# A change to a kernel

A Trainium2 kernel in raw Bass. Each change is traced through the code before it is run; then its result is given, and at the end why.

## The inputs

From the reference program:

~~~python
kernel_name = 'mk_xattn_ffn_d1_seqx_r4_265f0b'
~~~

The reference program's inputs, by name, type and shape:

~~~text
x: float32 [8, 112, 512]
ctx_512: float32 [8, 375, 128]
L0_xattn_Wq: float32 [512, 512]
L0_xattn_Wkv_expand: float32 [1024, 128]
L0_xattn_Wout: float32 [512, 512]
L0_ffn_gate_weight: float32 [8, 512]
L0_ffn_gate_up_weights: float32 [8, 704, 512]
L0_ffn_down_weights: float32 [8, 512, 352]
L0_ffn_shared_gate_up: float32 [1408, 512]
L0_ffn_shared_down: float32 [512, 704]
~~~

## The kernel

This version passes the check below. Parts that the changes do not touch are left out, as marked.

~~~python
import numpy as np
import concourse.bass as bass
from concourse import mybir
from concourse.alu_op_type import AluOpType as ALU
ACT = mybir.ActivationFunctionType
F32 = mybir.dt.float32
U32 = mybir.dt.uint32
I32 = mybir.dt.int32
F32R = mybir.dt.float32r
AX = mybir.AxisListType
P = 128
LN_EPS = 1e-5
MASKED = -3.0e38
class SbufMap:
    def __init__(self, nc):
        self.nc = nc
        self.at = -(-nc.sbuf_base // 32) * 32
    def region(self, nbytes):
        start, self.at = self.at, self.at + -(-nbytes // 32) * 32
        assert self.at <= self.nc.sbuf_usable_end, self.at
        return start
    def tensor(self, name, shape, dtype=F32):
        return self.inside([self.region(4 * int(np.prod(shape[1:]))), None], name, shape, dtype)
    def inside(self, cursor, name, shape, dtype=F32):
        nbytes = -(-4 * int(np.prod(shape[1:])) // 32) * 32
        t = self.nc.alloc_sbuf_tensor_at(name, shape, dtype, offset=cursor[0])
        cursor[0] += nbytes
        assert cursor[1] is None or cursor[0] <= cursor[1], name
        return t
def build(nc, x, ctxT, wqT, wkvT, woT, gateT, guT, dnT, sguT, sdnT, out):
    NB, SQ, H = x.shape
    L = ctxT.shape[0]
    C = H // P
    HD = 32
    NH = H // HD
    R = P // HD
    E = guT.shape[0]
    F = dnT.shape[1]
    FS = sdnT.shape[0]
    T = NB * SQ
    TOPK = 2
    NT = (TOPK * T + E * (P - 1)) // P
    BLK = 4
    NBLK = NB // BLK
    W = BLK * SQ
    NX = T // P
    XB = (BLK, NX - BLK)
    X0 = (0, BLK)
    XC = tuple(slice(X0[t] * P, (X0[t] + XB[t]) * P) for t in range(NBLK))
    WX = tuple(n * P for n in XB)
    RING = 2 * P
    assert NX * P == T and NX == 7
    FK = [(k, min(P, F - k)) for k in range(0, F, P)]
    FSK = [(k, min(P, FS - k)) for k in range(0, FS, P)]
    NJ = len(FSK)
    SCALE = float(np.float32(1.0) / np.sqrt(np.float32(HD)))
    assert L == P and NT == 21 and NB == 8 and R == 4
    m = SbufMap(nc)
    GU, DN = C * 2 * F, len(FK) * H
# ... lines 60 to 68 left out
    def loaded_and_split(cursor, name, shape):
        at = cursor[0]
        raw = m.inside(cursor, name, shape)
        lo = nc.alloc_sbuf_tensor_at(name + "_lo", shape, F32R, offset=at)
        return raw, (m.inside(cursor, name + "_hi", shape, F32R), lo)
    w_gate, w_gate2 = loaded_and_split(small, "w_gate", [P, C, E])
# ... lines 75 to 86 left out
    SD_BUF = (0, 1, 2, 0, 2, 1)
# ... lines 88 to 93 left out
    w_o, w_o2 = loaded_and_split(att, "w_o", [P, C, H])
    ctx, ctx2 = loaded_and_split(att, "ctx", [P, NB, SQ])
    mask = m.inside(att, "mask", [SQ, C, SQ])
# ... lines 97 to 100 left out
    qT = m.inside(att, "qT", [P, C, T])
    kT = [m.inside(att, f"kT{i}", [P, C, W]) for i in range(NBLK)]
    v_sb = m.inside(att, "v_sb", [SQ, H])
    score_at = [sg_end, shared_end - 2 * 4 * 2 * H]
    RP = 2
# ... lines 106 to 112 left out
    x2T = (nc.alloc_sbuf_tensor_at("x2T_hi", [P, C, T], F32R, offset=x2T_at),
           nc.alloc_sbuf_tensor_at("x2T_lo", [P, C, T], F32R, offset=wq_at))
    keep = [att[0], wq_at]
    keep_from = keep[0]
    XW = H + 8
# ... lines 118 to 155 left out
    before = sb("before", [P, NX + 1, E])
# ... lines 157 to 171 left out
    bank = [nc.alloc_psum_tensor(f"bank{i}", [P, 512], F32) for i in range(8)]
    S = bank[0:4]
    A, B, CC, D = bank[4:8]
    xs_dram = nc.dram_tensor("xs_dram", [NT * P, XW], F32, kind="Internal")
    def ring_parts(b):
        at = b * SQ % RING
        first = min(SQ, RING - at)
        parts = [(slice(at, at + first), slice(0, first))]
        if first < SQ:
            parts.append((slice(0, SQ - first), slice(first, SQ)))
        return parts
    names = (
        "x0 x0b xrest wq wkv wo wgate ctx0 ctx1 wsg0 wsg1 wsd0 wsd1 wsd2 we we_late "
        "const zt sel zero "
        "ctx_hi ctx_lo wkv_hi wkv_lo wkv_lo2 wq_hi wq_lo wq_lo2 wo_hi wo_lo wg_hi wg_lo wsg_hi wsg_lo wsd_hi wsd_lo "
        "bs1 st1 rs1a rs1b xn T1 xnT_hi xnT_lo Q QT K KT V Vs "
        "pmask S ms mask exp rr prob prob3 PT probT O oT_hi oT_lo "
        "op x1 bs2 st2 rs2a rs2b x2n T2 x2T_hi x2T_lo "
        "lgT lgs lg rt rtc lexp trip rank rk pos scat1 w2 scat2 tok ysum0 dest "
        "sg ssil sact sact_hi sact_lo sdn sres "
        "xin Tx xs_hi xs_lo gu_hi gu_lo dn_hi dn_lo eg esil eact Ta aT_hi aT_lo aT edn_split edn ey yst").split()
    s = {n: nc.alloc_semaphore(f"s_{n}") for n in names}
    with nc.Block() as block:
        @block.sync
        def _(sp):
            tiles_of = lambda dram, n0, n1: dram[n0 * P:n1 * P, :].rearrange("(n p) d -> p n d", p=P)
            x_rows = x.rearrange("b q d -> (b q) d")
            def load_ctx(k):
                at = slice(k * BLK, (k + 1) * BLK)
                sp.dma_start(ctx[:, at, :], ctxT[:, at, 0:SQ]).then_inc(s[f"ctx{k}"], 16)
            load_ctx(0)
            sp.dma_start(xres[:, 0, :], x_rows[0:P, :]).then_inc(s["x0"], 16)
            sp.dma_start(w_kv[:, :], wkvT).then_inc(s["wkv"], 16)
            sp.dma_start(xres[:, 1:BLK, :], tiles_of(x_rows, 1, BLK)).then_inc(s["x0b"], 16)
            sp.dma_start(w_q[:, :, :], wqT.rearrange("(c p) d -> p c d", p=P)).then_inc(s["wq"], 16)
            sp.dma_start(xres[:, BLK:NX, :], tiles_of(x_rows, BLK, NX)).then_inc(s["xrest"], 16)
            load_ctx(1)
            sp.dma_start(w_o[:, :, :], woT.rearrange("(c p) d -> p c d", p=P)).then_inc(s["wo"], 16)
            sp.dma_start(w_gate[:, :, :], gateT).then_inc(s["wgate"], 16)
            def load_sg(j):
                k, w = FSK[j]
                for n in range(2):
                    sp.dma_start(w_sg[j % 2][:, :, n * w:(n + 1) * w], sguT[:, :, n * FS + k:n * FS + k + w])\
                        .then_inc(s[f"wsg{j % 2}"], 16)
            def load_sd(j):
                k, w = FSK[j]
                sp.dma_start(w_sd[SD_BUF[j]][0:w, :], sdnT[k:k + w, :]).then_inc(s[f"wsd{SD_BUF[j]}"], 16)
            for j in range(2):
                load_sg(j)
                load_sd(j)
            sp.wait_ge(s["zt"], 2)
            sp.dma_start(xs_dram[:, :].rearrange("(n p) d -> p n d", p=P),
                         no_row[:, :].unsqueeze(1).to_broadcast([P, NT, XW])).then_inc(s["zero"], 16)
            sp.dma_start(out[T:T + P, :], no_row[:, 0:H]).then_inc(s["ysum0"], 16)
            def load_gu(e, sem):
                sp.dma_start(w_gu[:, e * GU:(e + 1) * GU], guT[e].rearrange("p c f -> p (c f)")).then_inc(sem, 16)
            def load_dn(e, sem):
                k2 = F // P * P
                at = w_dn[:, e * DN:(e + 1) * DN].rearrange("p (k d) -> p k d", d=H)
                sp.dma_start(at[:, 0:k2 // P, :],
                             dnT[e, 0:k2, :].rearrange("(k p) d -> p k d", p=P)).then_inc(sem, 16)
                sp.dma_start(at[0:F - k2, k2 // P, :], dnT[e, k2:F, :]).then_inc(sem, 16)
            sp.wait_ge(s["op"], NX)
            def next_sg(j):
                sp.wait_ge(s["sg"], NBLK * (j - 1))
                load_sg(j)
            def next_sd(j):
                if j >= 3:
                    sp.wait_ge(s["sdn"], NX * (SD_BUF.index(SD_BUF[j]) + 1))
                load_sd(j)
            def load_x(i):
                sp.dma_start(xs_in[:, 0:H], xs_dram[bass.ds(i * P, P), 0:H]).then_inc(s["xin"], 16)
# ... lines 244 to 273 left out
            def start_sum(n0, n1):
                sp.dma_start(tiles_of(out, n0, n1), xres[:, n0:n1, :]).then_inc(s["ysum0"], 16)
# ... lines 276 to 287 left out
        def _(pool):
            cnt = [0]
            def own(ins):
                cnt[0] += 1
                ins.then_inc(s["sel"], 1)
                pool.wait_ge(s["sel"], cnt[0])
# ... lines 294 to 299 left out
            pool.iota(no_row[:, H:H + 1].bitcast(I32), [[0, 1]], base=T, channel_multiplier=1).then_inc(s["zt"], 1)
            own(pool.memset(mask[:, :, :], 0.0))
            pool.affine_select(out=mask[:, :, :], in_=mask[:, :, :], compare_op=ALU.is_ge, fill=MASKED, base=0,
                               pattern=[[0, C], [-1, SQ]], channel_multiplier=1).then_inc(s["const"], 1)
            pool.wait_ge(s["const"], 3)
            def normalised(b, r):
                pool.wait_ge(s["rr"], R * b + r + 1)
                pool.tensor_tensor(prob[r][:, :, :], prob[r][:, :, :],
                                   rrow[:, r, :].unsqueeze(2).to_broadcast([SQ, C, SQ]), ALU.mult)\
                    .then_inc(s["prob3"], 1)
            def rstd(n, stats, var, rs, mv, own_sem, done):
                pool.wait_ge(s[stats], n + 1)
                pool.tensor_scalar(var[:, n, :], mv[:, n, 1:2], LN_EPS, 1.0, ALU.add, ALU.mult).then_inc(s[own_sem], 1)
                pool.wait_ge(s[own_sem], n + 1)
                pool.tensor_tensor(rs[:, n, :], var[:, n, :], minus_half[:, :], ALU.pow).then_inc(s[done], 1)
# ... lines 315 to 324 left out
            for n in range(BLK, NX):
                rstd(n, "st1", var1, rstd1, mv1, "rs1a", "rs1b")
            pool.wait_ge(s["wo"], 16)
            pool.tensor_copy(w_o2[0][:, :, :], w_o[:, :, :]).then_inc(s["wo_hi"], 1)
            pool.wait_ge(s["wo_hi"], 1)
            pool.tensor_tensor(w_o2[1][:, :, :], w_o[:, :, :], w_o2[0][:, :, :].bitcast(F32), ALU.subtract)\
# ... lines 331 to 358 left out
            def scatter(k, sem):
                for n in range(NX):
                    pool.indirect_dma_start(
                        out=xs_dram[:, :], out_offset=bass.IndirectOffsetOnAxis(ap=slot_i[:, k, n:n + 1], axis=0),
                        in_=x2n[:, n, :], in_offset=None).then_inc(s[sem], 16)
            scatter(0, "scat1")
            pool.wait_ge(s["scat1"], 16 * NX)
# ... lines 366 to 370 left out
            for i in range(NT):
# ... lines 372 to 374 left out
                pool.indirect_dma_start(
                    out=out[:, :], out_offset=bass.IndirectOffsetOnAxis(ap=dest[:, i, 0:1], axis=0),
                    in_=y_sb[i % 2][:, :], in_offset=None, compute_op=ALU.add).then_inc(s["yst"], 16)
        @block.tensor
        def _(pe):
            def transposes(dst, src):
                for c in range(C):
                    ins = pe.transpose(dst[:, c * P:(c + 1) * P], src[:, c * P:(c + 1) * P], ident[:, :])
                return ins
            def product(dst, terms, start=True, stop=True, first=0, last=None):
                passes = [(a[i], b[j]) for a, b in terms for i, j in ((1, 0), (0, 1), (0, 0))]
                for n, (a, b) in list(enumerate(passes))[first:last]:
                    ins = pe.matmul(dst, a, b, start=start and n == 0, stop=stop and n == len(passes) - 1)
                return ins
            def both(pair, *at):
                return tuple(t[at] for t in pair)
            every = slice(None)
            def t1(n, bank_):
                pe.wait_ge(s["xn"], n + 1)
                transposes(bank_, xn[n % 2]).then_inc(s["T1"], 1)
            def q_proj(k, j, bank_):
                product(bank_[:, 0:WX[k]], [(both(w_q2, every, c, slice(j * P, (j + 1) * P)), both(xnT[k], every, c, every))
                                        for c in range(C)]).then_inc(s["Q"], 1)
            def k_proj(k, j, bank_):
                product(bank_[:, 0:W], [(both(w_kv2, every, slice(j * P, (j + 1) * P)),
                                         both(ctx2, every, slice(k * BLK, (k + 1) * BLK), every))]).then_inc(s["K"], 1)
            def v_proj(n):
                product(A[0:SQ, :], [(both(ctx2, every, n, every), both(w_kv2, every, slice(H, 2 * H)))])\
                    .then_inc(s["V"], 1)
            def out_proj(n, first, last):
                pe.wait_ge(s["oT_hi"], n + 2)
                pe.wait_ge(s["oT_lo"], n + 2)
                at = n * P % RING
                ins = product(D[:, :], [(both(oT, every, c, slice(at, at + P)), both(w_o2, every, c, every))
                                        for c in range(C)], first=first, last=last)
                if last == 3 * C:
                    ins.then_inc(s["op"], 1)
            def t2(n):
                pe.wait_ge(s["x2n"], n + 1)
                transposes(B, x2n[:, n, :]).then_inc(s["T2"], 1)
            def scores(b):
                k, cols, q_cols = b // BLK, slice(b % BLK * SQ, (b % BLK + 1) * SQ), slice(b * SQ, (b + 1) * SQ)
                pe.wait_ge(s["QT"], C * (k + 1))
                pe.wait_ge(s["KT"], C * (k + 1))
                if b == 0:
                    pe.wait_ge(s["pmask"], 2)
                else:
                    pe.wait_ge(s["exp"], R * (b - 1) + RP)
                for r in range(RP):
                    pe.matmul(S[r][0:SQ, 0:C * SQ], ident_r[:, :], mask_r[:, :, :], start=True, stop=False)
                order = [(r, c) for c in range(C) for r in range(R)]
                for r, c in sorted(order) if b == 0 else order:
                    rows = slice(HD * r, HD * (r + 1))
                    ins = pe.matmul(S[r][0:SQ, c * SQ:(c + 1) * SQ], qT[rows, c, q_cols], kT[k][rows, c, cols],
                                    start=r >= RP, stop=r >= RP or c == C - 1)
                    if c == C - 1:
                        ins.then_inc(s["S"], 1)
            def shared_gu(j, t, halves=(0, 1)):
                k, w = FSK[j]
                n = NBLK * j + t
                dst = (S[2 * t], S[2 * t + 1])
                if t == 0 and halves[0] == 0:
                    pe.wait_ge(s["wsg_hi"], j + 1)
                    pe.wait_ge(s["wsg_lo"], j + 1)
                if j >= 1:
                    pe.wait_ge(s["sact"], n - NBLK + 1)
                for h in halves[0:-(-2 * w // P)]:
                    ins = product(dst[h][:, 0:WX[t]], [(both(w_sg2[j % 2], every, c, slice(h * P, (h + 1) * P)),
                                                    both(x2T, every, c, XC[t])) for c in range(C)])
                if halves[-1] == 1:
                    ins.then_inc(s["sg"], 1)
            def keep_busy(banks, times):
                with pe.Fori(0, times):
                    for b in banks:
                        pe.transpose(b[:, 0:P], ident[:, :], ident[:, :])
            pe.wait_ge(s["const"], 1)
            keep_busy((A, B, CC, D), 6)
            t1(0, S[0])
            for what in ("ctx_hi", "ctx_lo", "wkv_hi", "wkv_lo"):
                pe.wait_ge(s[what], 1)
            k_proj(0, 0, bank[4])
            for j in range(1, C):
                k_proj(0, j, bank[4 + j])
                t1(j, S[j])
            pe.wait_ge(s["xnT_lo"], 2)
            keep_busy(S[0:2], 5)
            for what, value in (("wq_hi", 2), ("wq_lo", 1), ("wq_lo2", 1), ("xnT_hi", BLK), ("xnT_lo", BLK)):
                pe.wait_ge(s[what], value)
            for j in range(C):
                pe.wait_ge(s["KT"], j + 1)
                q_proj(0, j, bank[4 + j])
                if BLK + j < NX:
                    t1(BLK + j, S[j])
            pe.wait_ge(s["wkv_lo2"], 1)
            pe.wait_ge(s["QT"], C - 1)
            v_proj(0)
            pe.wait_ge(s["ctx_hi"], 2)
            pe.wait_ge(s["ctx_lo"], 2)
            k_proj(1, 0, CC)
            pe.wait_ge(s["xnT_hi"], NX)
            pe.wait_ge(s["xnT_lo"], NX)
            scores(0)
            q_proj(1, 0, D)
            def fill(j):
                q_proj(1, j, D)
                k_proj(1, j, CC)
            def fill_next(b):
                pe.wait_ge(s["QT"], C + b + 1)
                pe.wait_ge(s["KT"], C + b + 1)
                if b >= 1:
                    pe.wait_ge(s["oT_hi"], b)
                    pe.wait_ge(s["oT_lo"], b)
                fill(b + 1)
            for b in range(NB):
                if b + 1 < NB:
                    pe.wait_ge(s["mask"], R * (b + 1))
                    scores(b + 1)
                else:
                    pe.wait_ge(s["mask"], R * NB)
                    pe.wait_ge(s["x2T_hi"], BLK)
                    pe.wait_ge(s["x2T_lo"], BLK)
                    shared_gu(0, 0, (0,))
                if 1 <= b < C - 1:
                    fill_next(b)
                if b >= 3:
                    t2(b - 3)
                for r in range(R):
                    if r == 2 and b == 0:
                        fill_next(0)
                    if r == 1 and b >= 2:
                        pe.wait_ge(s["QT"], C * NBLK if b >= C - 1 else C + b + 2)
                        if b >= 3:
                            pe.wait_ge(s["x1"], b - 2)
                        if b == 2:
                            pe.wait_ge(s["wo_hi"], 1)
                            pe.wait_ge(s["wo_lo"], 1)
                        out_proj(b - 2, 0, 7)
                    if r == 3 and b >= 2:
                        out_proj(b - 2, 7, 9)
                    if r < RP:
                        pe.wait_ge(s["prob"], RP * b + r + 1)
                    else:
                        pe.wait_ge(s["prob3"], (R - RP) * b + r - RP + 1)
                    if r == 0:
                        pe.wait_ge(s["Vs"], b + 1)
                    if r == 1 and b >= 3:
                        pe.wait_ge(s["x2T_hi"], b - 2)
                        pe.wait_ge(s["x2T_lo"], b - 2)
                    if r >= 2:
                        pe.wait_ge(s["probT"], R * b + r - 1)
                    for c in range(C):
                        ins = pe.transpose((A, B)[r % 2][0:SQ, c * SQ:(c + 1) * SQ], prob[r][:, c, :],
                                           ident[0:SQ, 0:SQ])
                    ins.then_inc(s["PT"], 1)
                if b >= 2:
                    out_proj(b - 2, 9, 3 * C)
                pe.wait_ge(s["KT"], C * NBLK if b >= C - 1 else C + b + 2)
                for h in range(NH):
                    r, c = h % R, h // R
                    if c == 0:
                        pe.wait_ge(s["probT"], R * b + r + 1)
                    ins = pe.matmul(CC[HD * r:HD * (r + 1), c * SQ:(c + 1) * SQ], v_sb[:, h * HD:(h + 1) * HD],
                                    probT[r][:, c, :], start=True, stop=True)
                ins.then_inc(s["O"], 1)
                if b + 1 < NB:
                    v_proj(b + 1)
            shared_gu(0, 0, (1,))
            t2(NX - 2)
            pe.wait_ge(s["x1"], NX - 1)
            out_proj(NX - 1, 0, 3 * C)
            def t_x(i):
                pe.wait_ge(s["xin"], 16 * i + 16)
                for c in range(C):
                    ins = pe.transpose(S[2][:, c * P:(c + 1) * P], xs_in[:, c * P:(c + 1) * P], ident[:, :])
                ins.then_inc(s["Tx"], 1)
            out_bank = (B, CC, D, A)
            def shared_down(j, t):
                k, w = FSK[j]
                pe.wait_ge(s["wsd_hi"], j + 1)
                pe.wait_ge(s["wsd_lo"], j + 1)
                pe.wait_ge(s["sact_hi"], NBLK * j + t + 1)
                pe.wait_ge(s["sact_lo"], NBLK * j + t + 1)
                for i in range(XB[t]):
                    if t > 0:
                        pe.wait_ge(s["sres"], NX * j + i + 1)
                    elif j > 0:
                        pe.wait_ge(s["sres"], NX * (j - 1) + i + 1 + (BLK if i < XB[1] else 0))
                    if i == BLK - 1 and j == 0:
                        pe.wait_ge(s["rt"], 1)
                    if i == BLK - 1 and j == 1:
                        pe.wait_ge(s["rk"], 2)
                    product(out_bank[i][:, :], [(both(act_s2[t], slice(0, w), slice(i * P, (i + 1) * P)),
                                                 both(w_sd2[SD_BUF[j]], slice(0, w), every))]).then_inc(s["sdn"], 1)
            def logits(t):
                product((CC, D)[t][0:E, 0:WX[t]], [(both(w_gate2, every, c, every), both(x2T, every, c, XC[t]))
                                                   for c in range(C)]).then_inc(s["lgT"], 1)
            pe.wait_ge(s["oT_lo"], NB)
            pe.wait_ge(s["wg_hi"], 1)
            pe.wait_ge(s["wg_lo"], 1)
            logits(0)
            pe.wait_ge(s["x2T_hi"], NX - 1)
            pe.wait_ge(s["x2T_lo"], NX - 1)
            t2(NX - 1)
            shared_gu(1, 0, (0,))
            pe.wait_ge(s["x2T_hi"], NX)
            pe.wait_ge(s["x2T_lo"], NX)
            shared_gu(0, 1)
            pe.wait_ge(s["x1"], NX)
            logits(1)
            shared_gu(1, 0, (1,))
            pe.wait_ge(s["lgs"], NBLK)
            for n in range(NX):
                ins = pe.transpose(A[:, n * E:(n + 1) * E], lgT[:, n * P:(n + 1) * P], ident[0:E, 0:E])
            ins.then_inc(s["lg"], 1)
            shared_down(0, 0)
            shared_gu(1, 1)
            shared_down(0, 1)
            shared_gu(2, 0)
            pe.wait_ge(s["trip"], 1)
            pe.wait_ge(s["sres"], BLK)
# ... lines 595 to 598 left out
            shared_down(1, 0)
            shared_gu(2, 1)
            shared_down(1, 1)
            for j in range(3, NJ):
                shared_gu(j, 0)
                shared_down(j - 1, 0)
                shared_gu(j, 1)
                shared_down(j - 1, 1)
            shared_down(NJ - 1, 0)
# ... lines 608 to 610 left out
            def gate_up(i, chunks=range(C)):
                pe.wait_ge(s["xs_hi"], i + 1)
                pe.wait_ge(s["xs_lo"], i + 1)
                for c in chunks:
                    pe.wait_ge(s["gu_hi"], C * i + c + 1)
                    pe.wait_ge(s["gu_lo"], C * i + c + 1)
                    for n, (x_, w_) in enumerate(((0, 1), (0, 0), (1, 0))):
                        for dst, f0 in ((S[0], 0), (S[1], F)):
                            ins = pe.matmul(dst[:, 0:F], xsT[x_][:, c, :], gu2[w_][:, c, f0:f0 + F],
                                            start=c == 0 and n == 0, stop=c == C - 1 and n == 2)
                    ins.then_inc(s["eg"], 1)
            def expert(i):
                return pe.value_load(eid[0:1, bass.ds(i, 1)], min_val=0, max_val=E - 1)
            def down(i, e):
                pe.wait_ge(s["aT_hi"], i + 1)
                pe.wait_ge(s["aT_lo"], i + 1)
                pe.wait_ge(s["dn_hi"], i + 1)
                pe.wait_ge(s["dn_lo"], i + 1)
                product(A[:, :], [(both(actT_split, every, every), both(dn2, every, every))], stop=False).then_inc(s["edn_split"], 1)
                pe.wait_ge(s["aT"], i + 1)
                for k, (_, w) in list(enumerate(FK))[1:]:
                    ins = pe.matmul(A[:, :], actT_plain[0:w, k - 1, :], w_dn[0:w, bass.ds(e * DN + k * H, H)],
                                    start=False, stop=k == len(FK) - 1)
                ins.then_inc(s["edn"], 1)
            def t_act(i):
                pe.wait_ge(s["eact"], i + 1)
                for k, (f0, w) in enumerate(FK):
                    ins = pe.transpose((S[3] if k == 0 else B)[0:w, k * P:(k + 1) * P], act_e[:, f0:f0 + w], ident[:, :])
                ins.then_inc(s["Ta"], 1)
# ... lines 640 to 666 left out
        def _(act):
            def copy_out(dst, src, sem):
                act.activation(dst, src, ACT.Copy).then_inc(s[sem], 1)
            def as_chunks(b, w=SQ, p=P):
                return b[0:p, 0:C * w].rearrange("p (c q) -> p c q", c=C)
            def hi(dst, src, sem):
                copy_out(dst, src, sem)
            def put_xnT(n, bank_):
                act.wait_ge(s["T1"], n + 1)
                at = n % BLK * P
                hi(xnT[n // BLK][0][:, :, at:at + P], as_chunks(bank_, P), "xnT_hi")
            def put_qT(k, j, bank_):
                act.wait_ge(s["Q"], C * k + j + 1)
                act.activation(qT[:, j, XC[k]], bank_[:, 0:WX[k]], ACT.Copy, scale=SCALE).then_inc(s["QT"], 1)
            def put_kT(k, j, bank_):
                act.wait_ge(s["K"], C * k + j + 1)
                copy_out(kT[k][:, j, :], bank_[:, 0:W], "KT")
            def put_v(n):
                act.wait_ge(s["V"], n + 1)
                copy_out(v_sb[:, :], A[0:SQ, :], "Vs")
            def put_x2T(n):
                act.wait_ge(s["T2"], n + 1)
                hi(x2T[0][:, :, n * P:(n + 1) * P], as_chunks(B, P), "x2T_hi")
            def sg_hi(j):
                act.wait_ge(s[f"wsg{j % 2}"], 32 * (j // 2 + 1))
                w2 = 2 * FSK[j][1]
                hi(w_sg2[j % 2][0][:, :, 0:w2], w_sg[j % 2][:, :, 0:w2], "wsg_hi")
            def sd_hi(j):
                act.wait_ge(s[f"wsd{SD_BUF[j]}"], 16 * SD_BUF[0:j + 1].count(SD_BUF[j]))
                w = FSK[j][1]
                hi(w_sd2[SD_BUF[j]][0][0:w, :], w_sd[SD_BUF[j]][0:w, :], "wsd_hi")
            def exps(b, r):
                act.wait_ge(s["mask"], R * b + r + 1)
                if b >= 1:
                    act.wait_ge(s["PT"], R * (b - 1) + r + 1)
                for c in range(C):
                    src = S[r][0:SQ, c * SQ:(c + 1) * SQ] if r < RP else score[r][:, c, :]
                    ins = act.activation(prob[r][:, c, :], src, ACT.Exp, bias=negmax[:, r, c:c + 1],
                                         accum_out=rowsum[:, r, c:c + 1])
                ins.then_inc(s["exp"], 1)
            def put_pT(b, r):
                act.wait_ge(s["PT"], R * b + r + 1)
                copy_out(probT[r][:, :, :], as_chunks((A, B)[r % 2], p=SQ), "probT")
            def put_oT(b):
                parts = ring_parts(b)
                for n, (to, of) in enumerate(parts):
                    ins = act.activation(oT[0][:, :, to], as_chunks(CC)[:, :, of], ACT.Copy)
                ins.then_inc(s["oT_hi"], 1)
            def ctx_hi(k):
                act.wait_ge(s[f"ctx{k}"], 16)
                at = slice(k * BLK, (k + 1) * BLK)
                hi(ctx2[0][:, at, :], ctx[:, at, :], "ctx_hi")
            ctx_hi(0)
            act.wait_ge(s["wkv"], 16)
            hi(w_kv2[0][:, :], w_kv[:, :], "wkv_hi")
            put_xnT(0, S[0])
            put_kT(0, 0, bank[4])
            act.wait_ge(s["wq"], 16)
            for j in range(1, C):
                if j <= 2:
                    at = slice((2 - j) * C // 2, (3 - j) * C // 2)
                    hi(w_q2[0][:, at, :], w_q[:, at, :], "wq_hi")
                put_kT(0, j, bank[4 + j])
                put_xnT(j, S[j])
            ctx_hi(1)
            for j in range(C):
                put_qT(0, j, bank[4 + j])
                if BLK + j < NX:
                    put_xnT(BLK + j, S[j])
            for r in range(R):
                exps(0, r)
            put_v(0)
            put_kT(1, 0, CC)
            put_qT(1, 0, D)
            for b in range(NB):
                if 1 <= b < C - 1:
                    put_qT(1, b + 1, D)
                    put_kT(1, b + 1, CC)
                if b >= 3:
                    put_x2T(b - 3)
                if b == 2:
                    act.wait_ge(s["wgate"], 16)
                    hi(w_gate2[0][:, :, :], w_gate[:, :, :], "wg_hi")
                put_pT(b, 0)
                if b == 0:
                    put_pT(b, 1)
                if b + 1 < NB:
                    exps(b + 1, 0)
                if b == 0:
                    put_qT(1, 1, D)
                    put_kT(1, 1, CC)
                for r in range(2 if b == 0 else 1, R):
                    put_pT(b, r)
                if b + 1 < NB:
                    exps(b + 1, 1)
                if b == NB - 1:
                    sg_hi(1)
                    sd_hi(1)
                act.wait_ge(s["O"], b + 1)
                put_oT(b)
                if b + 1 < NB:
                    put_v(b + 1)
                    exps(b + 1, 2)
                    exps(b + 1, 3)
                if b == 0:
                    sg_hi(0)
                    sd_hi(0)
            def shared_silu(j, t):
                w = FSK[j][1]
                act.wait_ge(s["sg"], NBLK * j + t + 1)
                act.activation(silu_s[t][0:w, :], S[2 * t][0:w, 0:WX[t]], ACT.Silu).then_inc(s["ssil"], 1)
            def shared_hi(j, t):
                w = FSK[j][1]
                n = NBLK * j + t
                if j >= 1:
                    act.wait_ge(s["sdn"], NX * (j - 1) + X0[t] + XB[t])
                act.wait_ge(s["sact"], n + 1)
                hi(act_s2[t][0][0:w, :], act_s[t][0:w, :], "sact_hi")
            def put_logits(t):
                act.wait_ge(s["lgT"], t + 1)
                copy_out(lgT[:, XC[t]], (CC, D)[t][0:E, 0:WX[t]], "lgs")
            put_x2T(NX - 2)
            shared_silu(0, 0)
            shared_hi(0, 0)
            put_x2T(NX - 1)
            put_logits(0)
            shared_silu(0, 1)
            shared_hi(0, 1)
            put_logits(1)
            sg_hi(2)
            shared_silu(1, 0)
            act.wait_ge(s["rt"], 1)
# ... lines 799 to 801 left out
            shared_hi(1, 1)
            sg_hi(3)
            sd_hi(2)
            for j in range(2, NJ):
                shared_silu(j, 0)
# ... lines 807 to 809 left out
                if j + 2 < NJ:
                    sg_hi(j + 2)
                if j + 1 < NJ:
                    sd_hi(j + 1)
            def xs_hi(i):
                act.wait_ge(s["Tx"], i + 1)
                hi(xsT[0][:, :, :], as_chunks(S[2], w=P), "xs_hi")
            def expert(i):
                return act.value_load(eid[0:1, i:i + 1], min_val=0, max_val=E - 1)
            def gu_hi(e, i, c, first=False):
                if not first:
                    act.wait_ge(s["eg"], C * (i - 1) + c + 1)
                hi(gu2[0][:, c, :], w_gu[:, bass.ds(e * GU + c * 2 * F, 2 * F)], "gu_hi")
            def dn_hi(e, i):
                if i >= 1:
                    act.wait_ge(s["edn_split"], i)
                hi(dn2[0][:, :], w_dn[:, bass.ds(e * DN, H)], "dn_hi")
            def silu(i):
                act.wait_ge(s["eg"], C * (i + 1))
                act.activation(silu_e[:, :], S[0][:, 0:F], ACT.Silu).then_inc(s["esil"], 1)
            def put_y(i):
                act.wait_ge(s["edn"], i + 1)
                if i >= 2:
                    act.wait_ge(s["yst"], 16 * (i - 1))
                act.activation(y_sb[i % 2][:, :], A[:, :], ACT.Copy, scale=dest[:, i, 1:2].bitcast(F32))\
                    .then_inc(s["ey"], 1)
            def put_actT(i):
                act.wait_ge(s["Ta"], i + 1)
                hi(actT_split[0][:, :], S[3][:, 0:P], "aT_hi")
                w = FK[-1][1]
                act.activation(actT_plain[:, 0, :], B[:, P:2 * P], ACT.Copy)
                act.activation(actT_plain[0:w, 1, :], B[0:w, 2 * P:3 * P], ACT.Copy).then_inc(s["aT"], 1)
# ... lines 842 to 871 left out
        def _(dve):
            def stats(n, bn, mv, own_sem, done):
                dve.bn_stats(bn[:, n, :], xres[:, n, :]).then_inc(s[own_sem], 1)
                dve.wait_ge(s[own_sem], n + 1)
                dve.bn_aggr(mv[:, n, :], bn[:, n, :]).then_inc(s[done], 1)
            def apply(n, dst, mv, rs, ready, done):
                dve.wait_ge(s[ready], n + 1)
                dve.tensor_scalar(dst, xres[:, n, :], mv[:, n, 0:1], rs[:, n, :],
                                  ALU.subtract, ALU.mult).then_inc(s[done], 1)
            def lo(parts, src, hi_sem, value, sem, at):
                dve.wait_ge(s[hi_sem], value)
                hi_, lo_ = (t[at] for t in parts)
                dve.tensor_tensor(lo_, src, hi_.bitcast(F32), ALU.subtract).then_inc(s[sem], 1)
            def as_chunks(b, w=SQ):
                return b[:, 0:C * w].rearrange("p (c q) -> p c q", c=C)
            def stats1(n):
                stats(n, bn1, mv1, "bs1", "st1")
            def apply1(n):
                if n >= 2:
                    dve.wait_ge(s["T1"], n - 1)
                apply(n, xn[n % 2][:, :], mv1, rstd1, "rs1b", "xn")
            def xnT_lo(n, bank_):
                at = n % BLK * P
                lo(xnT[n // BLK], as_chunks(bank_, P), "xnT_hi", n + 1, "xnT_lo", (slice(None), slice(None), slice(at, at + P)))
            def add_attention(n):
                dve.wait_ge(s["op"], n + 1)
                dve.tensor_tensor(xres[:, n, :], xres[:, n, :], D[:, :], ALU.add).then_inc(s["x1"], 1)
                dve.wait_ge(s["x1"], n + 1)
                stats(n, bn2, mv2, "bs2", "st2")
            def apply2(n):
                apply(n, x2n[:, n, 0:H], mv2, rstd2, "rs2b", "x2n")
            def x2T_lo(n):
                lo(x2T, as_chunks(B, P), "x2T_hi", n + 1, "x2T_lo", (slice(None), slice(None), slice(n * P, (n + 1) * P)))
            def sg_lo(j):
                at = (slice(None), slice(None), slice(0, 2 * FSK[j][1]))
                lo(w_sg2[j % 2], w_sg[j % 2][at], "wsg_hi", j + 1, "wsg_lo", at)
            def sd_lo(j):
                at = (slice(0, FSK[j][1]), slice(None))
                lo(w_sd2[SD_BUF[j]], w_sd[SD_BUF[j]][at], "wsd_hi", j + 1, "wsd_lo", at)
            def masked(b, r):
                dve.wait_ge(s["S"], R * b + r + 1)
                scores = S[r][0:SQ, 0:C * SQ].rearrange("p (c k) -> p c k", c=C)
                if r >= RP:
                    dve.tensor_tensor(score[r][:, :, :], scores, mask[:, :, :], ALU.add).then_inc(s["ms"], 1)
                    dve.wait_ge(s["ms"], (R - RP) * b + r - RP + 1)
                    scores = score[r][:, :, :]
                dve.tensor_reduce(negmax[:, r, :], scores, AX.X, ALU.max, negate=True).then_inc(s["mask"], 1)
            def normalised(b, r):
                dve.wait_ge(s["exp"], R * b + r + 1)
                dve.reciprocal(rrow[:, r, :], rowsum[:, r, :]).then_inc(s["rr"], 1)
                if r >= RP:
                    return
                dve.wait_ge(s["rr"], R * b + r + 1)
                dve.tensor_tensor(prob[r][:, :, :], prob[r][:, :, :],
                                  rrow[:, r, :].unsqueeze(2).to_broadcast([SQ, C, SQ]), ALU.mult)\
                   .then_inc(s["prob"], 1)
            whole = slice(None)
            def oT_lo(b):
                dve.wait_ge(s["oT_hi"], b + 1)
                for to, of in ring_parts(b):
                    ins = dve.tensor_tensor(oT[1][:, :, to], as_chunks(CC)[:, :, of], oT[0][:, :, to].bitcast(F32), ALU.subtract)
                ins.then_inc(s["oT_lo"], 1)
            dve.wait_ge(s["x0"], 16)
            stats1(0)
            def ctx_lo(k):
                dve.wait_ge(s[f"ctx{k}"], 16)
                at = slice(k * BLK, (k + 1) * BLK)
                lo(ctx2, ctx[:, at, :], "ctx_hi", k + 1, "ctx_lo", (whole, at, whole))
            ctx_lo(0)
            apply1(0)
            dve.wait_ge(s["wkv"], 16)
            keys = slice(0, H)
            lo(w_kv2, w_kv[:, keys], "wkv_hi", 1, "wkv_lo", (whole, keys))
            dve.wait_ge(s["x0b"], 16)
            stats1(1)
            stats1(2)
            apply1(1)
            xnT_lo(0, S[0])
            stats1(3)
            apply1(2)
            xnT_lo(1, S[1])
            apply1(3)
            dve.wait_ge(s["wq"], 16)
            half = slice(0, C // 2)
            lo(w_q2, w_q[:, half, :], "wq_hi", 2, "wq_lo", (whole, half, whole))
            for n in range(2, BLK):
                xnT_lo(n, S[n])
            dve.wait_ge(s["const"], 3)
            dve.tensor_copy(ident_r[:, :], ident[0:SQ, 0:SQ]).then_inc(s["pmask"], 1)
            dve.tensor_copy(mask_r[:, :, :], mask[:, :, :]).then_inc(s["pmask"], 1)
            ctx_lo(1)
            dve.wait_ge(s["xrest"], 16)
            stats1(BLK)
            for n in range(BLK, NX):
                if n + 1 < NX:
                    stats1(n + 1)
                apply1(n)
                if n > BLK:
                    xnT_lo(n - 1, S[n - 1 - BLK])
            xnT_lo(NX - 1, S[NX - 1 - BLK])
            for r in range(R):
                masked(0, r)
            for r in range(R):
                normalised(0, r)
            for b in range(NB):
                for r in range(R):
                    if b + 1 < NB:
                        masked(b + 1, r)
                    if b >= 4 and r == 0 or b == 3 and r == 1:
                        x2T_lo(b - 3)
                if b == 2:
                    lo(w_gate2, w_gate[:, :, :], "wg_hi", 1, "wg_lo", (whole, whole, whole))
                if b >= 2:
                    add_attention(b - 2)
                if b + 1 < NB:
                    normalised(b + 1, 0)
                    normalised(b + 1, 1)
                if b >= 2:
                    apply2(b - 2)
                oT_lo(b)
                if b + 1 < NB:
                    normalised(b + 1, 2)
                    normalised(b + 1, 3)
                if b == 0:
                    sg_lo(0)
                    sd_lo(0)
                if b == NB - 1:
                    sg_lo(1)
                    sd_lo(1)
            add_attention(NX - 1)
            x2T_lo(NX - 2)
            apply2(NX - 1)
            def shared_act(j, t):
                k, w = FSK[j]
                n = NBLK * j + t
                dve.wait_ge(s["ssil"], n + 1)
                if j >= 1:
                    dve.wait_ge(s["sdn"], NX * (j - 1) + X0[t] + XB[t])
                up = S[2 * t + 1][0:w, 0:WX[t]] if 2 * w > P else S[2 * t][w:2 * w, 0:WX[t]]
                dve.tensor_tensor(act_s[t][0:w, :], up, silu_s[t][0:w, :], ALU.mult).then_inc(s["sact"], 1)
                lo(act_s2[t], act_s[t][0:w, :], "sact_hi", n + 1, "sact_lo", (slice(0, w), whole))
            def add_shared(j, t, first=0, last=None):
                for i in range(XB[t])[first:last]:
                    n = X0[t] + i
                    dve.wait_ge(s["sdn"], NX * j + n + 1)
                    dve.tensor_tensor(xres[:, n, :], xres[:, n, :], (B, CC, D, A)[i][:, :], ALU.add)\
                       .then_inc(s["sres"], 1)
            cnt = [0]
            def link(ins):
                cnt[0] += 1
                ins.then_inc(s["rtc"], 1)
                dve.wait_ge(s["rtc"], cnt[0])
            def over_e(v):
                return v.unsqueeze(2).to_broadcast([P, NX, E])
            def pick(p, top, first, oh):
                link(dve.tensor_reduce(top, p[:, :, :], AX.X, ALU.max))
                link(dve.tensor_tensor(eq[:, :, :], p[:, :, :], over_e(top), ALU.is_equal))
                link(dve.tensor_tensor(cand[:, :, :], eq[:, :, :], down8[:, :, :], ALU.mult))
                link(dve.tensor_reduce(first[:, :], cand[:, :, :], AX.X, ALU.max))
                link(dve.tensor_tensor(oh[:, :, :], down8[:, :, :], over_e(first[:, :]), ALU.is_equal))
            shared_act(0, 0)
            x2T_lo(NX - 1)
            shared_act(0, 1)
            sg_lo(2)
            dve.wait_ge(s["lg"], 1)
            dve.wait_ge(s["const"], 4)
# ... lines 1038 to 1043 left out
            link(dve.reciprocal(lrec[:, :], lsum[:, :]))
            link(dve.tensor_tensor(prb[:, :, :], pexp[:, :, :], over_e(lrec[:, :]), ALU.mult))
            pick(prb, weight, first1, oh1)
            link(dve.scalar_tensor_tensor(out=prb2[:, :, :], in0=oh1[:, :, :], scalar=-2.0, in1=prb[:, :, :],
                                          op0=ALU.mult, op1=ALU.add))
            pick(prb2, second_w[:, :], first2, oh2)
            link(dve.tensor_tensor(picked[:, 0:NX, :], oh1[:, :, :], oh2[:, :, :], ALU.add))
# ... lines 1051 to 1058 left out
            shared_act(1, 1)
            sg_lo(3)
            sd_lo(2)
            dve.wait_ge(s["rank"], 2)
            dve.tensor_copy(rank[:, :, :], A[:, 0:NX * E].rearrange("p (n e) -> p n e", e=E)).then_inc(s["rk"], 1)
# ... lines 1064 to 1068 left out
            link(dve.tensor_tensor(tilesb[:, :, :], tiles[:, :].unsqueeze(1).to_broadcast([P, E, E]),
                                   below[:, :, :], ALU.mult))
            link(dve.tensor_reduce(base[:, :], tilesb[:, :, :], AX.X, ALU.add))
            link(dve.scalar_tensor_tensor(out=slot[:, :, :], in0=base[:, :].unsqueeze(1).to_broadcast([P, NX, E]),
                                          scalar=float(P), in1=rank[:, :, :],
                                          op0=ALU.mult, op1=ALU.add))
            link(dve.tensor_tensor(slot1[:, :, :], slot[:, :, :], oh1[:, :, :], ALU.mult))
            link(dve.tensor_tensor(slot2[:, :, :], slot[:, :, :], oh2[:, :, :], ALU.mult))
            with nc.allow_low_precision(reason="slots are whole numbers under 2^24, exact in both types"):
                dve.tensor_reduce(slot_i[:, 0, :], slot1[:, :, :], AX.X, ALU.add).then_inc(s["pos"], 1)
# ... lines 1079 to 1081 left out
            link(dve.tensor_reduce(eid_f[:, :], started[:, :, :], AX.X, ALU.add))
            dve.tensor_scalar(eid[:, :], eid_f[:, :], -1.0, None, ALU.add).then_inc(s["pos"], 1)
            for j in range(2, NJ):
                for t in range(NBLK):
# ... lines 1086 to 1092 left out
            def xs_lo(i):
                lo(xsT, as_chunks(S[2], P), "xs_hi", i + 1, "xs_lo", (whole, whole, whole))
            def expert(i):
                return dve.value_load(eid[0:1, i:i + 1], min_val=0, max_val=E - 1)
            def gu_lo(e, i, c):
                lo(gu2, w_gu[:, bass.ds(e * GU + c * 2 * F, 2 * F)], "gu_hi", C * i + c + 1, "gu_lo", (whole, c, whole))
            def dn_lo(e, i):
                lo(dn2, w_dn[:, bass.ds(e * DN, H)], "dn_hi", i + 1, "dn_lo", (whole, whole))
            def expert_act(i):
                dve.wait_ge(s["esil"], i + 1)
                dve.tensor_tensor(act_e[:, :], S[1][:, 0:F], silu_e[:, :], ALU.mult).then_inc(s["eact"], 1)
            def aT_lo(i):
                lo(actT_split, S[3][:, 0:P], "aT_hi", i + 1, "aT_lo", (whole, whole))
# ... lines 1106 to 1126 left out
def kernel(x, ctx_512, L0_xattn_Wq, L0_xattn_Wkv_expand, L0_xattn_Wout, L0_ffn_gate_weight,
# ... lines 1128 to 1130 left out
    def by_rows(w):
        t = np.swapaxes(np.asarray(w), -1, -2)
        t = t.reshape(*t.shape[:-2], t.shape[-2] // P, P, t.shape[-1])
        return np.swapaxes(t, -3, -2)
# ... lines 1135 to 1148 left out
    args = [nc.dram_tensor(n, a.shape, F32, kind="ExternalInput").ap() for n, a in arrays.items()]
    tokens, width = x.shape[0] * x.shape[1], x.shape[2]
    out = nc.dram_tensor("out", [tokens + P, width], F32, kind="ExternalOutput").ap()
# ... lines 1152 to 1155 left out
~~~

## The check

Each version is built for the chip and then run in the instruction-level simulator with its race detector on. The run must end, and the outputs must be finite and agree with the reference within bounds. A version can fail by a data race, a semaphore race, a deadlock, NaN or inf, wrong values, a read of memory that it has not written, or a refusal by the build. The simulator fills memory that was never written with NaN and refuses most reads of bytes that still belong to an earlier tile.

## Change 1, to the kernel above

~~~diff
--- before.py
+++ after.py
@@ -206,8 +206,6 @@
             sp.dma_start(w_q[:, :, :], wqT.rearrange("(c p) d -> p c d", p=P)).then_inc(s["wq"], 16)
             sp.dma_start(xres[:, BLK:NX, :], tiles_of(x_rows, BLK, NX)).then_inc(s["xrest"], 16)
             load_ctx(1)
-            sp.dma_start(w_o[:, :, :], woT.rearrange("(c p) d -> p c d", p=P)).then_inc(s["wo"], 16)
-            sp.dma_start(w_gate[:, :, :], gateT).then_inc(s["wgate"], 16)
             def load_sg(j):
                 k, w = FSK[j]
                 for n in range(2):
@@ -216,9 +214,12 @@
             def load_sd(j):
                 k, w = FSK[j]
                 sp.dma_start(w_sd[SD_BUF[j]][0:w, :], sdnT[k:k + w, :]).then_inc(s[f"wsd{SD_BUF[j]}"], 16)
-            for j in range(2):
-                load_sg(j)
-                load_sd(j)
+            load_sg(0)
+            load_sd(0)
+            sp.dma_start(w_o[:, :, :], woT.rearrange("(c p) d -> p c d", p=P)).then_inc(s["wo"], 16)
+            sp.dma_start(w_gate[:, :, :], gateT).then_inc(s["wgate"], 16)
+            load_sg(1)
+            load_sd(1)
             sp.wait_ge(s["zt"], 2)
             sp.dma_start(xs_dram[:, :].rearrange("(n p) d -> p n d", p=P),
                          no_row[:, :].unsqueeze(1).to_broadcast([P, NT, XW])).then_inc(s["zero"], 16)
@@ -468,12 +469,12 @@
             pe.wait_ge(s["wkv_lo2"], 1)
             pe.wait_ge(s["QT"], C - 1)
             v_proj(0)
+            pe.wait_ge(s["xnT_hi"], NX)
+            pe.wait_ge(s["xnT_lo"], NX)
+            scores(0)
             pe.wait_ge(s["ctx_hi"], 2)
             pe.wait_ge(s["ctx_lo"], 2)
             k_proj(1, 0, CC)
-            pe.wait_ge(s["xnT_hi"], NX)
-            pe.wait_ge(s["xnT_lo"], NX)
-            scores(0)
             q_proj(1, 0, D)
             def fill(j):
                 q_proj(1, j, D)
@@ -489,16 +490,14 @@
                 if b + 1 < NB:
                     pe.wait_ge(s["mask"], R * (b + 1))
                     scores(b + 1)
-                else:
-                    pe.wait_ge(s["mask"], R * NB)
-                    pe.wait_ge(s["x2T_hi"], BLK)
-                    pe.wait_ge(s["x2T_lo"], BLK)
-                    shared_gu(0, 0, (0,))
                 if 1 <= b < C - 1:
                     fill_next(b)
-                if b >= 3:
-                    t2(b - 3)
                 for r in range(R):
+                    if r == 1 and b == NB - 1:
+                        pe.wait_ge(s["mask"], R * NB)
+                        pe.wait_ge(s["x2T_hi"], BLK)
+                        pe.wait_ge(s["x2T_lo"], BLK)
+                        shared_gu(0, 0, (0,))
                     if r == 2 and b == 0:
                         fill_next(0)
                     if r == 1 and b >= 2:
@@ -517,9 +516,9 @@
                         pe.wait_ge(s["prob3"], (R - RP) * b + r - RP + 1)
                     if r == 0:
                         pe.wait_ge(s["Vs"], b + 1)
-                    if r == 1 and b >= 3:
-                        pe.wait_ge(s["x2T_hi"], b - 2)
-                        pe.wait_ge(s["x2T_lo"], b - 2)
+                    if r == 1 and b >= 4:
+                        pe.wait_ge(s["x2T_hi"], b - 3)
+                        pe.wait_ge(s["x2T_lo"], b - 3)
                     if r >= 2:
                         pe.wait_ge(s["probT"], R * b + r - 1)
                     for c in range(C):
@@ -536,9 +535,13 @@
                     ins = pe.matmul(CC[HD * r:HD * (r + 1), c * SQ:(c + 1) * SQ], v_sb[:, h * HD:(h + 1) * HD],
                                     probT[r][:, c, :], start=True, stop=True)
                 ins.then_inc(s["O"], 1)
+                if b >= 3:
+                    t2(b - 3)
                 if b + 1 < NB:
                     v_proj(b + 1)
             shared_gu(0, 0, (1,))
+            pe.wait_ge(s["x2T_hi"], NX - 2)
+            pe.wait_ge(s["x2T_lo"], NX - 2)
             t2(NX - 2)
             pe.wait_ge(s["x1"], NX - 1)
             out_proj(NX - 1, 0, 3 * C)
@@ -733,17 +736,18 @@
                 put_qT(0, j, bank[4 + j])
                 if BLK + j < NX:
                     put_xnT(BLK + j, S[j])
+                if j == 1:
+                    sg_hi(0)
+                if j == 2:
+                    sd_hi(0)
+            put_v(0)
             for r in range(R):
                 exps(0, r)
-            put_v(0)
-            put_kT(1, 0, CC)
-            put_qT(1, 0, D)
+                if r == 0:
+                    put_kT(1, 0, CC)
+                if r == 2:
+                    put_qT(1, 0, D)
             for b in range(NB):
-                if 1 <= b < C - 1:
-                    put_qT(1, b + 1, D)
-                    put_kT(1, b + 1, CC)
-                if b >= 3:
-                    put_x2T(b - 3)
                 if b == 2:
                     act.wait_ge(s["wgate"], 16)
                     hi(w_gate2[0][:, :, :], w_gate[:, :, :], "wg_hi")
@@ -752,9 +756,6 @@
                     put_pT(b, 1)
                 if b + 1 < NB:
                     exps(b + 1, 0)
-                if b == 0:
-                    put_qT(1, 1, D)
-                    put_kT(1, 1, CC)
                 for r in range(2 if b == 0 else 1, R):
                     put_pT(b, r)
                 if b + 1 < NB:
@@ -764,13 +765,13 @@
                     sd_hi(1)
                 act.wait_ge(s["O"], b + 1)
                 put_oT(b)
+                if b >= 3:
+                    put_x2T(b - 3)
                 if b + 1 < NB:
-                    put_v(b + 1)
+                    if b >= 2:
+                        put_v(b + 1)
                     exps(b + 1, 2)
                     exps(b + 1, 3)
-                if b == 0:
-                    sg_hi(0)
-                    sd_hi(0)
             def shared_silu(j, t):
                 w = FSK[j][1]
                 act.wait_ge(s["sg"], NBLK * j + t + 1)
@@ -926,6 +927,15 @@
                                   rrow[:, r, :].unsqueeze(2).to_broadcast([SQ, C, SQ]), ALU.mult)\
                    .then_inc(s["prob"], 1)
             whole = slice(None)
+            def put_qT(j):
+                dve.wait_ge(s["Q"], C + j + 1)
+                dve.tensor_scalar(qT[:, j, XC[1]], D[:, 0:WX[1]], SCALE, None, ALU.mult).then_inc(s["QT"], 1)
+            def put_kT(j):
+                dve.wait_ge(s["K"], C + j + 1)
+                dve.tensor_copy(kT[1][:, j, :], CC[:, 0:W]).then_inc(s["KT"], 1)
+            def put_v(n):
+                dve.wait_ge(s["V"], n + 1)
+                dve.tensor_copy(v_sb[:, :], A[0:SQ, :]).then_inc(s["Vs"], 1)
             def oT_lo(b):
                 dve.wait_ge(s["oT_hi"], b + 1)
                 for to, of in ring_parts(b):
@@ -969,6 +979,8 @@
                 if n > BLK:
                     xnT_lo(n - 1, S[n - 1 - BLK])
             xnT_lo(NX - 1, S[NX - 1 - BLK])
+            sg_lo(0)
+            sd_lo(0)
             for r in range(R):
                 masked(0, r)
             for r in range(R):
@@ -977,8 +989,9 @@
                 for r in range(R):
                     if b + 1 < NB:
                         masked(b + 1, r)
-                    if b >= 4 and r == 0 or b == 3 and r == 1:
-                        x2T_lo(b - 3)
+                if b < C - 1:
+                    put_qT(b + 1)
+                    put_kT(b + 1)
                 if b == 2:
                     lo(w_gate2, w_gate[:, :, :], "wg_hi", 1, "wg_lo", (whole, whole, whole))
                 if b >= 2:
@@ -989,12 +1002,13 @@
                 if b >= 2:
                     apply2(b - 2)
                 oT_lo(b)
+                if b >= 3:
+                    x2T_lo(b - 3)
                 if b + 1 < NB:
+                    if b < 2:
+                        put_v(b + 1)
                     normalised(b + 1, 2)
                     normalised(b + 1, 3)
-                if b == 0:
-                    sg_lo(0)
-                    sd_lo(0)
                 if b == NB - 1:
                     sg_lo(1)
                     sd_lo(1)
~~~

### Trace

1. Hunks in diff order.
   - SP: `w_o`, `w_gate` move after `load_sg(0)`, `load_sd(0)` (wsg0, wsd0, wo, wgate).
   - PE prologue: `scores(0)` now precedes the ctx waits and `k_proj(1, 0, CC)`.
   - PE loop: `shared_gu(0, 0, (0,))` moves to b=7, r=1; `t2(b - 3)` moves after the O matmuls; the B guard becomes x2T >= b-3 for b >= 4; a new wait for NX-2 precedes `t2(NX - 2)`.
   - ACT: `sg_hi(0)`, `sd_hi(0)` move into the first `put_qT` loop; `put_v(0)`, `put_kT(1,0)`, `put_qT(1,0)` are re-interleaved with `exps`; the later `put_qT`/`put_kT` go; `put_x2T` moves after `put_oT`; `put_v(b+1)` stays only for b >= 2.
   - DVE: new `put_qT`, `put_kT`, `put_v`; `x2T_lo` moves after `oT_lo`; `sg_lo(0)`, `sd_lo(0)` move earlier.

2. Sizes. D holds 512 columns and takes H, so H=512, C=4. T=7*128=896 and NB=8, so SQ=112, W=448, WX=(512, 384). Banks: A=4, B=5, CC=6, D=7.

3. SP. Nothing in the moved group waits. wsg0 still gets two increments of 16 and `sg_hi(0)` waits 32; wsd0 gets 16 and is waited at 16. wo and wgate are only issued later, and their consumers wait for the full 16. The Trainium skill's DMA page says that only the full count means that the data landed; these semaphores keep one transfer group each at this stage. This closes.

4. PE prologue. Does `scores(0)` overwrite S banks that are still read? `t1(4..6)` used S[0..2]; the waits `xnT_hi`, `xnT_lo` >= NX moved along with `scores(0)` and precede it. S[3] held tile 3, also under 7. `kT[0]` and `qT` are covered inside by QT >= 4 and KT >= 4. `pmask` comes from DVE before `ctx_lo(1)`. CC was bank 6, read by the third `put_qT`, under `QT >= C - 1`. D, bank 7, is free by QT >= 4 inside `scores(0)`. `k_proj(1,0)` keeps its ctx waits, directly in front.

5. ACT prologue. `put_v(0)` waits V >= 1; `v_proj(0)` precedes `scores(0)` on PE. `exps(0,0)` waits mask >= 1, from DVE. `put_kT(1,0)` waits K >= 5, after `scores(0)` and `ctx_lo` 2, both free of ACT's later work. `put_qT(1,0)` waits Q >= 5, next on PE. DVE's `sg_lo(0)` waits `wsg_hi` >= 1, which ACT gives after `put_xnT(5)`. Can that block `xnT_lo`? No, `xnT_lo(NX - 1)` is before it, and ACT reaches `put_xnT(6)` at j=2 without needing `sg_lo`. No cycle.

6. Could the earlier `sg_hi(0)` write bytes still in use? Raw and lo of `w_sg[0]` share bytes and were already loaded by an unguarded DMA. The hi half's address, and that of `xn`, `xnT`, lie in left-out lines 60 to 112, so an overlay of it on a buffer dying during block 0 cannot be tested here. No printed line shows such an overlay.

7. QT and KT now have two incrementing engines. Counts 1 to 5 come from ACT, 6 to 8 from DVE. Can DVE's sixth come before ACT's fifth? DVE `put_qT(1)` waits Q >= 6; `q_proj(1,1)` is issued in `fill_next(0)` after QT >= 5 and KT >= 5. `put_kT(1)` waits K >= 6, behind the same waits. Ordered.

8. Vs: ACT gives 1, DVE gives 2 and 3 (`if b < 2`), ACT gives 4 onward (`if b >= 2`). `put_v(1)` waits V >= 2, and `v_proj(1)` follows PE's Vs >= 1 at b=0. `put_v(3)` on ACT waits V >= 4, and `v_proj(3)` follows Vs >= 3 at b=2. Eight increments in total, with single-valued waits. WAR on `v_sb`: `v_proj(b+1)` follows the O matmuls, and the skill's TensorE page states that matmuls complete in program order, so V implies that O has read `v_sb`.

9. Iteration b=0 for deadlock. PE: `scores(1)` needs mask 4 and exp 2. DVE: `masked(1, 0..3)`, then `put_qT(1)` waits for Q 6. PE reaches it after r=0 and r=1 transposes, which need prob 1, 2 (DVE did `normalised(0, *)` before the loop) and Vs 1. Then r=2 and 3 need prob3 from Pool and probT 1, 2 from ACT. ACT runs `put_pT(0,0)`, `put_pT(0,1)`, `exps(1,0)` (mask 5, available), and the rest. O(0) waits KT >= 6, given by DVE's `put_kT(1)`, which stands before `oT_lo(0)`. DVE `normalised(1,0)`, `(1,1)` wait exp 6, which ACT gives before its O wait. `oT_lo(0)` needs `put_oT(0)`; `put_v(1)` needs V 2, after O(0). All advance.

10. Iterations b=1 and 2. `fill_next(1)`: QT 6, KT 6, oT 1, all from iteration 0. DVE `put_qT(2)` waits Q 7, given early in b=1. At b=2 `fill_next(2)` needs QT 7, KT 7, oT 2; DVE gives QT 8, KT 8 before `add_attention(0)`. `out_proj(0)` writes D only after QT >= 8, so DVE's D read is over. `scores(4)` at b=3 needs QT 8, KT 8: met. DVE's `put_kT(3)` frees CC before O(2) by KT >= 8.

11. Legality. `tensor_scalar(..., SCALE, None, ALU.mult)` has the form of the existing `eid` line with `None`; it and `tensor_copy` read one fp32 PSUM operand and write fp32 SBUF, which the PSUM page allows to VectorE. `qT`, `kT`, `v_sb` are fp32 as before.

12. Bank B. `t2(b-3)` after O(b): O waits probT 4b+1 to 4b+4, so `put_pT(b,3)` has read B. The next writer is r=1 at b+1, under x2T >= (b+1)-3 = b-2, exactly the count after tile b-3. At b=4 that is 1, at b=7 it is 4. After the loop, `t2(5)` waits 5, covering `t2(4)`. The lo read by DVE follows ACT's hi read by `x2T_hi`, so the two engines do not meet on B.

13. Progress with the moved `t2`. At b=3: x2n >= 1 comes from `apply2(0)` at DVE b=2. ACT `put_x2T(0)` follows `put_oT(3)`; DVE `x2T_lo(0)` follows `oT_lo(3)`; PE issues `t2(0)` after O(3). Neither engine owes PE anything between. At b=7: `x2T_lo(4)` needs `t2(4)`, issued before any wait on `add_attention(6)`. Then `t2(5)`, `out_proj(6)`, `add_attention(6)`, `x2T_lo(5)` follow.

14. `shared_gu(0, 0, (0,))` at b=7, r=1 writes S[0]. Readers: `masked(7,0)` by mask >= 32, and `exps(7,0)` on ACT. PE has just waited prob >= 15 for r=0, which DVE gives after exp >= 29. It reads x2T tiles 0 to 3, waited at 4; tile 3 was transposed at b=6. The `(1,)` half writes S[1] after prob 16, so `exps(7,1)` is past. The instructions inserted between transposes use other banks (S[0] against A, B).

15. Pool's middle lines are left out. On DVE the relative order of `add_attention`, `normalised`, `apply2` is unchanged, and `put_v` and `x2T_lo` inserted before `normalised(b+1, 2)` depend on no Pool result still pending: prob3 of block b is needed only by O(b), whose rr came in an earlier DVE iteration.

16. Weighing. No printed place fails. The riskiest new access is DVE's reads of D and CC with ACT handing QT, KT over to DVE; `fill_next`'s QT >= C+b+1 and KT >= C+b+1 order the increments, and QT >= 8 before `out_proj(0)` and the KT wait before O close the bank reuse. What remains is the unseen address of the early `sg_hi(0)`, `sd_hi(0)` writes. The forecast is that the version passes.

Verdict before the run: it passes the check (chance of passing: 83 in 100).

### Result

The version passed the check. It also gave the right result on a Trainium2 chip.

## Why change 1 passed

A near version failed with a data race:

~~~text
PsumBankConflict: PSUM bank conflict (core 0): PE WRITE(bank1) and the earlier DVE READ(bank1) both use PSUM bank 1, partitions 0-31, and nothing orders them: the earlier instruction is DVE instruction #33 and engine PE is only synchronized with DVE instructions through #32.
Prior Instruction I-4160 : DVE TensorTensor wait:S[s_xnT_hi]>=6 out=[dt.float32r@xnT1_lo_98_set+128:[[1536, 128], [384, 4], [1, 128]]] in=[dt.float32@bank1_set:[[512, 128], [1, 512]], dt.float32@xnT1_hi_97_set+128:[[1536, 128], [384, 4], [1, 128]]] op=AluOpType.subtract  update:S[s_xnT_lo]++1
[cut]
~~~

From that version to this one:

~~~diff
--- before.py
+++ after.py
@@ -470,10 +470,10 @@
             pe.wait_ge(s["QT"], C - 1)
             v_proj(0)
+            pe.wait_ge(s["xnT_hi"], NX)
+            pe.wait_ge(s["xnT_lo"], NX)
             scores(0)
             pe.wait_ge(s["ctx_hi"], 2)
             pe.wait_ge(s["ctx_lo"], 2)
             k_proj(1, 0, CC)
-            pe.wait_ge(s["xnT_hi"], NX)
-            pe.wait_ge(s["xnT_lo"], NX)
             q_proj(1, 0, D)
             def fill(j):
~~~

The likeliest break was `scores(0)`, moved ahead of `k_proj(1, 0, CC)`. It writes S[0] to S[3], while `t1(BLK + j, S[j])` put tiles 4, 5 and 6 in S[0], S[1] and S[2], where ACT and DVE still read them. The version holds because `pe.wait_ge(s["xnT_hi"], NX)` and `pe.wait_ge(s["xnT_lo"], NX)` moved too and stand before `scores(0)`.

The near version issued `scores(0)` first. Its own waits are QT 4, KT 4 and pmask 2. QT 4 places ACT past `put_xnT(6)` but says nothing of DVE's low-part reads in `xnT_lo(5)` and `xnT_lo(6)`. The message names I-4160, the subtract that waits `s_xnT_hi` >= 6 and reads bank1: `xnT_lo(5, S[1])`, DVE #33. PE is synchronized through #32, likely `apply1(6)`, which `t1(6)` waits for by `xn` >= 7; on DVE it follows `xnT_lo(4)`, so S[0] was covered and S[1] was not. The cut message does not print the PE instruction; it is likely the mask matmul of `scores(0)` into S[1].

The rule, from the message and the Trainium skill's PSUM page: PE and DVE may not use one bank and quadrant unordered. The near version on a chip: not run.

The trace in hindsight. Step 4 decided it: it asked whether `scores(0)` overwrites S banks still read and closed that with the two moved waits, which the near version has only after `k_proj(1, 0, CC)`. Step 16 ranked the hand-over of D and CC as riskiest instead; the near run failed on S[1].

Step 15 is false where it says prob3 "is needed only by O(b)": the PE transposes for r = 2 and 3 wait for it, by `pe.wait_ge(s["prob3"], (R - RP) * b + r - RP + 1)`, before O(b). Its conclusion stands, since the rr of block b comes in an earlier DVE iteration or before the loop.

Steps 6 and 15 rested partly on left-out addresses and Pool lines; the pass settles both for the simulator, and the chip gave the right result.

To carry over. When a PE write into reused PSUM banks is moved earlier, check that the waits for every engine's last read of those banks, here both `xnT_hi` and `xnT_lo`, move in front of it as well.
